# A change to a kernel

A Trainium2 kernel in raw Bass. Each change is traced through the code before it is run; then its result is given, and at the end why.

## The inputs

From the reference program:

~~~python
kernel_name = 'mk_seq_postln_d1_jaxref_r4_d54b74'
_drawn_inputs = setup_inputs
def setup_inputs(seed: int=0):
    np.random.seed(seed)
    _w = jnp.asarray
    def _L0_attn_setup():
        import jax, jax.numpy as jnp
        import numpy as np
        DIM = 256
        B, N = (8, 1024)
        EPS = 1e-06
        key = jax.random.key(seed)
        k1, k2, k3, k4 = jax.random.split(key, 4)
        x = jax.random.normal(k1, (B, N, DIM), dtype=jnp.float32)
        s = 1.0 / np.sqrt(DIM)
        W_qkv = jax.random.uniform(k2, (3 * DIM, DIM), jnp.float32, -s, s)
        W_out = jax.random.uniform(k3, (DIM, DIM), jnp.float32, -s, s)
        b_out = jax.random.uniform(k4, (DIM,), jnp.float32, -s, s)
        return {'x': x, 'W_qkv': W_qkv, 'W_out': W_out, 'b_out': b_out}
    _L0_attn_in = _L0_attn_setup()
    def _L0_ffn_setup():
        import jax, jax.numpy as jnp
        import numpy as np
        B, T, D, E, H, K = (4, 512, 256, 8, 512, 2)
        key = jax.random.key(seed)
        k0, k1, k2, k3 = jax.random.split(key, 4)
        x = jax.random.normal(k0, (B, T, D), dtype=jnp.float32)
        router_w = jax.random.normal(k1, (E, D), dtype=jnp.float32) * D ** (-0.5)
        w1 = jax.random.normal(k2, (E, D, H), dtype=jnp.float32) * D ** (-0.5)
        w2 = jax.random.normal(k3, (E, H, D), dtype=jnp.float32) * H ** (-0.5)
        return {'x': x, 'router_w': router_w, 'w1': w1, 'w2': w2}
    _L0_ffn_in = _L0_ffn_setup()
    _d = {'L0_attn_x': _L0_attn_in['x'], 'L0_attn_W_qkv': _L0_attn_in['W_qkv'], 'L0_attn_W_out': _L0_attn_in['W_out'], 'L0_attn_b_out': _L0_attn_in['b_out'], 'L0_ffn_router_w': _L0_ffn_in['router_w'], 'L0_ffn_w1': _L0_ffn_in['w1'], 'L0_ffn_w2': _L0_ffn_in['w2']}
    _x0 = _d['L0_attn_x']
    _d['L0_attn_x'] = jax.random.normal(jax.random.fold_in(jax.random.key(seed), 1), (2, 4096, 256), dtype=_x0.dtype)
    del _x0
    return _d
def setup_inputs(seed=0):
    import zlib
    import numpy as np
    out = dict(_drawn_inputs(seed))
    spreads = {}
    factors = {}
    for name, (base, spread) in spreads.items():
        noise = np.random.default_rng([zlib.crc32(name.encode()), seed]).standard_normal(out[name].shape)
        drawn = base * np.exp(spread * noise) if base else spread * noise
        out[name] = jnp.asarray(drawn.astype(out[name].dtype))
    for name, factor in factors.items():
        out[name] = (out[name] * factor).astype(out[name].dtype)
    return out
~~~

## The kernel

This version passes the check below. Parts that the changes do not touch are left out, as marked.

~~~python
import concourse.bass as bass
from concourse import mybir
from contextlib import ExitStack
def linear_attention_then_top2_experts(nc, x_in, w_qkv, w_out, b_out, router_w, w1_in, w2_in, out):
    f32, f16, bf16, i32 = mybir.dt.float32, mybir.dt.float16, mybir.dt.bfloat16, mybir.dt.int32
    ALU = mybir.AluOpType
    ACT = mybir.ActivationFunctionType
    AX = mybir.AxisListType
    ds = bass.ds
    P = 128
    B, T, D = x_in.shape
    E, _, H = w1_in.shape
    DC, HC = D // P, H // P
    NT = T // P
    GT = 4
    NG = NT // GT
# ... lines 17 to 21 left out
    ROW = D + 4
# ... lines 23 to 34 left out
    with ctx:
        def sb(name, shape, dt):
            return ctx.enter_context(nc.sbuf_tensor(name, shape, dt))
        def sem(name):
            return ctx.enter_context(nc.semaphore(name))
        X = sb("X", [P, B * NT, ROW], f32)
        XH = X[:, :, :].bitcast(f16)
# ... lines 42 to 69 left out
        BB = sb("BB", [P, D], f32)
# ... lines 71 to 92 left out
        KAP = sb("KAP", [P, E], f32)
        STW = STG[:, :, :].rearrange("p k w -> p (k w)")
        TN = NT * E
        TA = STW[:, 0:TN].rearrange("p (t e) -> p t e", e=E)
        TB = STW[:, TN:2 * TN].rearrange("p (t e) -> p t e", e=E)
        OH = STW[:, 2 * TN:4 * TN].rearrange("p (k t e) -> p k t e", k=2, e=E)
# ... lines 99 to 103 left out
        SMALL = sb("SMALL", [P, 12, NT], f32)
        MX, CM, SL, GA = SMALL[:, 0:2, :], SMALL[:, 2:4, :], SMALL[:, 4:6, :], SMALL[:, 6:12, :]
# ... lines 106 to 128 left out
            cut[0] += words
            return Qb[:, a:a + words]
        XG = region(8 * ROW).rearrange("p (j c) -> p j c", j=8)
        XGH = XG.bitcast(f16)
        XTF = region(2 * DC * P).bitcast(f16).rearrange("p (u s) -> p u s", u=2)
        RL = region(2 * H).rearrange("p (u h) -> p u h", u=2)
        H32 = region(2 * H).rearrange("p (u h) -> p u h", u=2)
        HHL = region(2 * H).bitcast(f16).rearrange("p (u s h) -> p u s h", u=2, s=2)
        YS = region(4 * D).rearrange("p (j d) -> p j d", j=4)
        C6 = region(4 * 6).rearrange("p (u d) -> p u d", u=4)
        CV = region(4 * 2).rearrange("p (u d) -> p u d", u=4)
        CW = region(4 * 8).rearrange("p (u d) -> p u d", u=4)
        YG = KS[:, :, :, :].rearrange("p u t d -> p (u t d)").rearrange("p (u k d) -> p u k d", u=4, k=2)
        SF = XTW[:, 0:4 * D].rearrange("p (u d) -> p u d", u=4)
# ... lines 143 to 150 stand in the diff
        s_raw, s_late, s_bias = sem("s_raw"), sem("s_late"), sem("s_bias")
        s_x = [sem(f"s_x{i}") for i in range(4)]
        s_w = [sem(f"s_w{i}") for i in range(2)]
        s_tail = sem("s_tail")
        const_done, pool_chain, setup_chain = sem("const_done"), sem("pool_chain"), sem("setup_chain")
        set_mm, set_ev = sem("set_mm"), sem("set_ev")
        xt_mm, xt_ev, k_mm, k_ev, q_mm, q_ev, kx_mm, b_add = (sem(n) for n in (
            "xt_mm", "xt_ev", "k_mm", "k_ev", "q_mm", "q_ev", "kx_mm", "b_add"))
        m_mm, m_ev = sem("m_mm"), sem("m_ev")
        w_max, w_all, w_scale, w_hi, w_lo, w_step = (sem(n) for n in ("w_max", "w_all", "w_scale", "w_hi", "w_lo", "w_step"))
        u_mm, z_step, x2_pair, x2_done, st_done, mv_done, var_rdy, sd_rdy, nw_step, rs_rdy, x1_rdy, hi_rdy, lo_rdy = (sem(n) for n in (
            "u_mm", "z_step", "x2_pair", "x2_done", "st_done", "mv_done", "var_rdy", "sd_rdy", "nw_step", "rs_rdy", "x1_rdy", "hi_rdy", "lo_rdy"))
        r_step, ex_in, ex_out, mask_rdy, cnt_mm, cnt_used, r_done = (sem(n) for n in (
            "r_step", "ex_in", "ex_out", "mask_rdy", "cnt_mm", "cnt_used", "r_done"))
        s_scat = [sem(f"s_scat{b}") for b in range(B)]
        s_g = [sem(f"s_g{i}") for i in range(4)]
        t_mm, t_ev, z_mm, z_ev, rt_mm, sq_ev, h_cp, h_ev, y_mm, y_ev, meta, meta_step = (sem(n) for n in (
            "t_mm", "t_ev", "z_mm", "z_ev", "rt_mm", "sq_ev", "h_cp", "h_ev", "y_mm", "y_ev", "meta", "meta_step"))
        s_y = [sem(f"s_y{i}") for i in range(4)]
        s_yg = [sem(f"s_yg{i}") for i in range(4)]
        s_o = [sem(f"s_o{i}") for i in range(4)]
        c_step, c_var, c_sd, cn_step, c_rs, c_out = (sem(n) for n in ("c_step", "c_var", "c_sd", "cn_step", "c_rs", "c_out"))
# ... lines 173 to 179 stand in the diff
        GAP_K2 = 5
        MIX = PAIRS // GAPS
        assert PAIRS == GAPS * MIX + 1
        def pairs_of(g):
            return range(min(GAPS * g, PAIRS), min(GAPS * (g + 1), PAIRS))
        def each_group(eng, body):
            body(0, 0)
            body(1, 1)
            with eng.Fori(1, NG // 2) as i:
                for u in range(2):
                    body(i * 2 + u, u)
        @block.sync
        def _(sp):
            sp.dma_start(RQK[:, :, :], w_qkv[0:2 * D, :].rearrange("(a p) d -> p a d", p=P)).then_inc(s_raw, 16)
            sp.dma_start(RR[:, :], router_w).then_inc(s_raw, 16)
            for g in range(2):
                sp.dma_start(X[:, g * GT:(g + 1) * GT, 0:D], xf[:, g * GT:(g + 1) * GT, :]).then_inc(s_x[g], 16)
            sp.dma_start(BCOL[:, :], b_out.rearrange("(c p) -> p c", p=P), allow_slow_non_contiguous=True).then_inc(s_bias, 16)
            sp.dma_start(BB[:, :], b_out.rearrange("(o d) -> o d", o=1).broadcast_to([P, D])).then_inc(s_bias, 16)
# ... lines 199 to 212 left out
            for g in range(2, 4):
                sp.dma_start(X[:, g * GT:(g + 1) * GT, 0:D], xf[:, g * GT:(g + 1) * GT, :]).then_inc(s_x[g], 16)
            def load_x(i):
                for k in range(4):
                    sp.wait_ge(s_x[k], i * 16)
                    gi = i * 4 + k
                    sp.dma_start(X[:, ds(gi * GT, GT), 0:D], xf[:, ds(gi * GT, GT), :]).then_inc(s_x[k], 16)
# ... lines 220 to 284 left out
        def _(pool):
# ... lines 286 to 296 left out
            nc.gpsimd.iota(REV[:], [[-1, E]], base=E, channel_multiplier=0, allow_small_or_imprecise_dtypes=True)
            nc.gpsimd.iota(TOK[:], [[P, B * NT]], base=0, channel_multiplier=1, allow_small_or_imprecise_dtypes=True)
            nc.gpsimd.iota(JROW[:], [[1, ST]], base=0, channel_multiplier=0, allow_small_or_imprecise_dtypes=True)
            nc.gpsimd.iota(PCOL[:], [[0, 1]], base=0, channel_multiplier=1,
                           allow_small_or_imprecise_dtypes=True).then_inc(const_done, 1)
            def add_bias(gi):
                pool.wait_ge(kx_mm, gi + 1)
                nc.gpsimd.tensor_tensor(X[:, gi * GT:(gi + 1) * GT, 0:D], X[:, gi * GT:(gi + 1) * GT, 0:D],
                                        BB[:, :].rearrange("p (o d) -> p o d", o=1).broadcast_to([P, GT, D]), ALU.add).then_inc(b_add, 1)
            for e in range(E):
                pool.wait_ge(w_max, e * 2 + 2)
                nc.gpsimd.partition_all_reduce(AMX[:, :], AM[:, :], P, bass.bass_isa.ReduceOp.absmax).then_inc(w_all, 1)
                add_bias(e)
            def low_part(g):
                pool.wait_ge(hi_rdy, g + 1)
                nc.gpsimd.tensor_tensor(XH[:, g * GT:(g + 1) * GT, D:2 * D], X1[:, g % 2, :, :],
                                        XH[:, g * GT:(g + 1) * GT, 0:D], ALU.subtract).then_inc(lo_rdy, 1)
            for g in range(MIX + 1):
                for p in pairs_of(g):
                    if p % 2 == 0 and p >= 2:
                        low_part(p // 2 - 1)
                if g == MIX:
                    low_part(NG - 1)
                add_bias(NG + g)
            def scatter_tile(b, t, k):
                nc.gpsimd.indirect_dma_start(
                    out=x_slots, out_offset=bass.IndirectOffsetOnAxis(ap=IDX[:, b, k, t:t + 1], axis=0),
                    in_=X[:, t + b * NT, :], in_offset=None).then_inc(s_scat[b], 16)
            def scatter_padding(b):
                for e in range(E):
                    nc.gpsimd.indirect_dma_start(
                        out=x_slots, out_offset=bass.IndirectOffsetOnAxis(ap=PIDX[:, b, e:e + 1], axis=0),
                        in_=PADROW[:, :], in_offset=None, bounds_check=NS * P - 1, oob_is_err=False).then_inc(s_scat[b], 16)
            def scatter_result(j, v):
                pool.wait_ge(y_ev, j + 1)
                nc.gpsimd.indirect_dma_start(
                    out=y_rows, out_offset=bass.IndirectOffsetOnAxis(ap=YID[:, j % 8, :], axis=0),
                    in_=YS[:, v, :], in_offset=None, bounds_check=last_row, oob_is_err=False).then_inc(s_y[v], 16)
            last_row = pool.to_reg(2 * B * T - 1)
            pool.wait_ge(s_tail, B * E * 16)
            pool.wait_ge(r_done, 1)
            scatter_padding(0)
# ... lines 339 to 347 stand in the diff
            scatter_padding(1)
            j = EARLY
# ... lines 350 to 356 stand in the diff
                scatter_result(j, j % 4)
                n = (j - (ST + E - 4)) // 2
                if j % 2 == 0 and 0 <= n < NT:
                    u = n % 4
                    pool.wait_ge(s_yg[u], 16 * (n // 4 + 1))
                    nc.gpsimd.tensor_tensor(YG[:, u, 0, :], YG[:, u, 0, :], YG[:, u, 1, :], ALU.add).then_inc(yg_step, 1)
                    pool.wait_ge(yg_step, 2 * n + 1)
                    nc.gpsimd.tensor_tensor(YG[:, u, 1, :], XH[:, n, 0:D], XH[:, n, D:2 * D], ALU.add).then_inc(yg_step, 1)
            for g in range(NG):
                y = YW[g // 4][:, g % 4, :, :, :]
                pool.wait_ge(s_yt[g % 2], 32 * (g // 2 + 1))
                nc.gpsimd.tensor_tensor(y[:, 0, :, :], y[:, 0, :, :], y[:, 1, :, :], ALU.add).then_inc(y_sum, 1)
        @block.tensor
        def _(pe):
# ... lines 371 to 404 left out
            def transpose_x(gi, k, first=False):
                pe.wait_ge(s_x[k], 16 * (gi // 4 + 1) if isinstance(gi, int) else (gi - k) * 4 + 16)
                for c in range(DC):
                    if not first:
                        pe.wait_ge(xt_ev, gi * 2 - 1 + c)
                    for t in range(GT):
                        last = nc.tensor.transpose(PS[:, c, t * P:(t + 1) * P],
                                                   X[:, ds(gi * GT + t, 1), c * P:(c + 1) * P].rearrange("p o c -> p (o c)"), ID[:])
                    last.then_inc(xt_mm, 1)
            def apply_pair(p):
                if p % GAPS:
                    pe.wait_ge(x2_pair, p)
                else:
                    pe.wait_ge(xt_ev, (NG + p // GAPS) * 2 + 4)
# ... lines 419 to 424 left out
            def project(gi, u, first=False, gap=lambda k: None):
                pe.wait_ge(xt_ev, gi * 2 + 2)
                for t in range(GT):
                    if not (first and t < 2):
                        pe.wait_ge(k_ev, gi * GT + (t - 1))
                    for c in range(DC):
                        last = nc.tensor.matmul(PS[:, 2 + t % 2, 0:DR], XT[:, u, c, t * P:(t + 1) * P], WKR[:, c, :],
                                                start=(c == 0), stop=(c == DC - 1))
                    last.then_inc(k_mm, 1)
                    if t % 2 == 1:
                        gap(t // 2)
                for m in range(DC):
                    if not first:
                        pe.wait_ge(q_ev, gi * 2 + (m - 1))
                    for c in range(DC):
                        last = nc.tensor.matmul(PS[:, 4 + m, :], WQT[:, c, m * P:(m + 1) * P], XT[:, u, c, :],
                                                start=(c == 0), stop=(c == DC - 1))
                    last.then_inc(q_mm, 1)
                    gap(2 + m)
                for t in range(GT):
                    pe.wait_ge(k_ev, gi * GT + (t + 1))
                    for m in range(DC):
                        last = nc.tensor.matmul(PS[:, 6 + m, 0:D + 2], KS[:, u, t, m * P:(m + 1) * P],
                                                X[:, ds(gi * GT + t, 1), 0:D + 2].rearrange("p o c -> p (o c)"),
                                                start=False, stop=False, skip_group_check=True)
                    if t == 1:
                        gap(4)
                last.then_inc(kx_mm, 1)
            def attention_sums(b):
                g0 = b * NG
                transpose_x(g0, 0, first=(b == 0))
                if b == 0:
                    pe.wait_ge(set_ev, 3)
                for m in range(DC):
                    nc.tensor.matmul(PS[:, 6 + m, 0:D + 2], ZERO[:, 0:P], ZERO[:, :], start=True, stop=False, skip_group_check=True)
                for g in range(g0, g0 + NG):
                    if g + 1 < g0 + NG:
                        if b == 1 and 1 <= g - g0 <= MIX + 1:
                            pe.wait_ge(x2_pair, pairs_of(g - g0 - 1)[-1] + 1)
                        if b == 1 and g - g0 == MIX + 2:
                            pe.wait_ge(cnt_used, 1)
                        transpose_x(g + 1, (g + 1) % 4)
                    if b == 1 and g - g0 <= MIX:
# ... lines 468 to 474 stand in the diff
                        project(g, g % 2, first=(g == 0))
                        if g == 0:
                            setup_after_0()
                        if g == 1:
                            setup_after_1()
                for m in range(DC):
                    last = nc.tensor.matmul(PS[:, 6 + m, 0:D + 2], ZERO[:, 0:P], ZERO[:, :], start=False, stop=True, skip_group_check=True)
                last.then_inc(m_mm, 1)
                pe.wait_ge(m_ev, 3 * b + 1)
                for m in range(DC):
                    for c in range(DC):
                        last = nc.tensor.transpose(PS[:, 0, c * D + m * P:c * D + (m + 1) * P], KXS[:, m, c * P:(c + 1) * P], ID[:])
                last.then_inc(m_mm, 1)
# ... lines 488 to 503 left out
            def count_slots(b):
                pe.wait_ge(mask_rdy, b + 1)
                if b == 0:
                    pe.wait_ge(xt_ev, (NG + MIX + 1) * 2 + 4)
                nc.tensor.matmul(PS[:, 0, COUNTS], UPPER[:], MK[:, :, :].rearrange("p e t -> p (e t)"), start=True, stop=True)
                nc.tensor.matmul(PS[:, 1, COUNTS], ONESB[:], MK[:, :, :].rearrange("p e t -> p (e t)"),
                                 start=True, stop=True).then_inc(cnt_mm, 1)
# ... lines 511 to 560 left out
            def step(s, k, w1, w2):
                known = isinstance(s, int)
                if known and s == COUNT_STEP + 1:
# ... lines 564 to 570 left out
                if known and s == COUNT_STEP:
                    pe.wait_ge(t_ev, s + 1)
                    count_slots(1)
                if not known or 0 <= s - 3 < NS:
                    second_product(s - 3, (k - 3) % 8, w2, first=known and s - 3 < 2)
            for i in range(PEEL // 8):
# ... lines 577 to 580 left out
            with pe.Fori(PEEL // 8, NS // 8) as i:
# ... lines 582 to 598 left out
        def _(act):
# ... lines 600 to 614 left out
            def norm_sqrt(gi):
                act.wait_ge(var_rdy, gi + 1)
                own = slice(gi % NG * GT, (gi % NG + 1) * GT)
                nc.scalar.activation(SD[:, own], VAR[:, own], ACT.Sqrt).then_inc(sd_rdy, 1)
            def norm_apply(gi):
# ... lines 620 to 623 left out
                for t in range(GT):
                    last = nc.scalar.activation(X1[:, u, t, :], X[:, gi * GT + t, 0:D],
                                                ACT.Identity, bias=NB[:, u, t:t + 1], scale=RS2[:, u, t:t + 1])
                last.then_inc(x1_rdy, 1)
                act.wait_ge(x1_rdy, gi + 1)
                nc.scalar.copy(XH[:, gi * GT:(gi + 1) * GT, 0:D], X1[:, u, :, :]).then_inc(hi_rdy, 1)
            def gate_exp(b):
                act.wait_ge(ex_in, b + 1)
                nc.scalar.activation(GA[:, 1, :], GA[:, 0, :], ACT.Exp).then_inc(ex_out, 1)
            sums_part(0, 0)
            sums_part(1, 1)
            expert_part(0)
            with act.Fori(1, NG // 2) as i:
                for u in range(2):
                    sums_part(i * 2 + u, u)
                    expert_part(i * 2 + (u - 1))
            expert_part(NG - 1)
            sums_part(NG, 0)
# ... lines 642 to 648 stand in the diff
                        norm_apply(p // 2 - 1)
                if g == MIX:
                    norm_apply(NG - 1)
                if g == MIX + 1:
                    gate_exp(0)
            norm_sqrt(NG)
            for g in range(1, NG):
                norm_sqrt(NG + g)
                norm_apply(NG + g - 1)
            norm_apply(2 * NG - 1)
            def act_relu(j, v):
                act.wait_ge(z_mm, j + 1)
                if not (isinstance(j, int) and j < 2):
                    act.wait_ge(rt_mm, j - 1)
# ... lines 663 to 690 left out
            for s in range(PEEL):
                act_step(s, s % 8)
                if s == COUNT_STEP:
                    gate_exp(1)
            with act.Fori(PEEL // 8, ST // 8 + 1) as i:
                for k in range(8):
                    act_step(i * 8 + k, k, pair=i * 4 + ((k - 3) // 2 + 1))
            def with_output(i, n, first=False):
                for k in range(8):
# ... lines 700 to 702 left out
                    elif not (first and k == 0):
# ... lines 704 to 723 left out
        def _(dve):
            V = nc.vector
            def bc(ap, shape):
                return ap.broadcast_to(shape)
            nc.vector.memset(ONESB[:], 1.0)
            nc.vector.memset(ONES[:], 1.0)
            nc.vector.memset(X[:, :, D:D + 1], 1.0)
            nc.vector.memset(X[:, :, D + 1:D + 2], 0.0)
# ... lines 732 to 746 left out
            V.tensor_copy(LB[:, 1, :, :], bc(BCOL[:, :].rearrange("p (c o) -> p c o", o=1), [P, DC, P])).then_inc(set_ev, 1)
# ... lines 748 to 756 left out
            def expert_max(e, k):
# ... lines 758 to 760 left out
                V.tensor_reduce(AM[:, k:k + 1], STG[:, k, :], AX.X, ALU.max, apply_absolute_value=True).then_inc(w_max, 1)
            def expert_scale(e):
# ... lines 763 to 773 left out
                V.tensor_scalar(SG[:, 0, :], SG[:, 1, :], 2.0 ** 14, None, ALU.mult).then_inc(w_scale, 1)
            def expert_low(e, k):
# ... lines 776 to 778 left out
                V.scalar_tensor_tensor(
# ... lines 780 to 782 left out
                    op0=ALU.mult, op1=ALU.subtract).then_inc(w_lo, 1)
# ... lines 784 to 794 left out
            def sums_part(gi, u, b, gap):
                first = isinstance(gi, int) and gi < 2
                for t in range(GT):
                    dve.wait_ge(k_mm, gi * GT + (t + 1))
                    if t == 0 and not first:
                        dve.wait_ge(kx_mm, gi - 1)
                    V.tensor_copy(XR[:, b, ds((gi - b * NG) * GT + t, 1), :].rearrange("p o e -> p (o e)"), PS[:, 2 + t % 2, D:DR])
                    V.tensor_scalar(KS[:, u, t, :], PS[:, 2 + t % 2, 0:D], 0.0, EPS, ALU.max, ALU.add).then_inc(k_ev, 1)
                    if t >= 1:
                        gap(gi, GAP_K2 if t == 2 else t // 2)
                for m in range(DC):
                    dve.wait_ge(q_mm, gi * 2 + (m + 1))
                    V.tensor_scalar(Q[:, m, ds((gi - b * NG) * (GT * P), GT * P)], PS[:, 4 + m, :], 0.0, EPS,
                                    ALU.max, ALU.add).then_inc(q_ev, 1)
                    gap(gi, 2 + m)
                gap(gi, 4)
# ... lines 811 to 818 left out
            def own_of(g):
                return slice(g * GT, (g + 1) * GT)
            def mean_var(gi, eps=EPS_LN):
# ... lines 822 to 827 left out
                V.tensor_scalar(VAR[:, own_of(g)], MV[:, u, :, 1:2].rearrange("p t o -> p (t o)"), eps, None,
                                ALU.add).then_inc(var_rdy, 1)
            def pair_stats(p):
                dve.wait_ge(x2_pair, p + 1)
                for t in (2 * p, 2 * p + 1):
                    last = V.bn_stats(ST6[:, p // 2 % 2, t % GT, :], X[:, t, 0:D])
                if p % 2 == 1:
                    last.then_inc(st_done, 1)
            def residual_pair(p):
                v = p % 2
                dve.wait_ge(u_mm, 2 * p + 2)
                V.tensor_scalar(ZT[:, v, 0:2], PS[:, 0:2, DEN:DEN + 1].rearrange("p t o -> p (t o)"), EPS, None, ALU.add).then_inc(z_step, 1)
# ... lines 840 to 842 left out
                dve.wait_ge(b_add, p // 2 + 1)
                V.tensor_tensor(LG[:, 2 * p:2 * p + 2, :], PS[:, 0:2, D:DR],
                                bc(ZR[:, v, 0:2].rearrange("p (t o) -> p t o", o=1), [P, 2, E]), ALU.mult)
                for k in range(2):
                    x = X[:, 2 * p + k, 0:D]
                    last = V.scalar_tensor_tensor(out=x, in0=PS[:, k, 0:D], scalar=ZR[:, v, k:k + 1], in1=x,
                                                  op0=ALU.mult, op1=ALU.add)
                last.then_inc(x2_pair, 1)
                if v == 0 and p >= 2:
                    inverse_std(0, p // 2 - 1, beside=lambda t: pair_stats(p) if t == 0 else None)
                else:
                    pair_stats(p)
                if v == 1:
                    mean_var(p // 2)
            def residual_group(g):
                gi, u = NG + g, g % 2
                dve.wait_ge(u_mm, gi * GT + GT)
                V.tensor_scalar(ZT[:, u, :], PS[:, 4 * u:4 * u + GT, DEN:DEN + 1].rearrange("p t o -> p (t o)"), EPS, None,
                                ALU.add).then_inc(z_step, 1)
                if g >= 3:
                    low_part(gi - 3)
# ... lines 864 to 870 stand in the diff
                    x = X[:, gi * GT + t, 0:D]
                    last = V.scalar_tensor_tensor(out=x, in0=PS[:, 4 * u + t, 0:D], scalar=ZR[:, u, t:t + 1], in1=x,
                                                  op0=ALU.mult, op1=ALU.add)
                last.then_inc(x2_done, 1)
                def stats(t):
                    dve.wait_ge(x2_done, g + 1)
                    last = V.bn_stats(ST6[:, u, t, :], X[:, gi * GT + t, 0:D])
                    if t == GT - 1:
                        last.then_inc(st_done, 1)
                if g == 0:
                    for t in range(GT):
                        stats(t)
                else:
                    inverse_std(1, g - 1, beside=stats)
                mean_var(gi)
            def inverse_std(b, g, scale=XS, beside=lambda t: None):
                gi, u = b * NG + g, g % 2
                own = own_of(g)
                n = [gi * 5]
                def then(ins, t=None):
                    ins.then_inc(nw_step, 1)
                    n[0] += 1
                    if t is not None:
                        beside(t)
                    dve.wait_ge(nw_step, n[0])
                dve.wait_ge(sd_rdy, gi + 1)
                then(V.reciprocal(NW[:, 0, :], SD[:, own]), 0)
                then(V.tensor_tensor(NW[:, 1, :], NW[:, 0, :], NW[:, 0, :], ALU.mult), 1)
                then(V.tensor_tensor(NW[:, 2, :], NW[:, 1, :], VAR[:, own], ALU.mult), 2)
                then(V.tensor_scalar(NW[:, 3, :], NW[:, 2, :], -0.5, 1.5, ALU.mult, ALU.add), 3)
                if b < B:
                    V.tensor_copy(MEAN[:, own], MV[:, u, :, 0:1].rearrange("p t o -> p (t o)"))
                    V.tensor_tensor(RSTD[:, own], NW[:, 0, :], NW[:, 3, :], ALU.mult)
                then(V.scalar_tensor_tensor(out=RS2[:, u, :], in0=NW[:, 0, :], scalar=scale, in1=NW[:, 3, :],
                                            op0=ALU.mult, op1=ALU.mult))
                V.scalar_tensor_tensor(out=NB[:, u, :], in0=RS2[:, u, :], scalar=-1.0,
                                       in1=MV[:, u, :, 0:1].rearrange("p t o -> p (t o)"),
                                       op0=ALU.mult, op1=ALU.mult).then_inc(rs_rdy, 1)
            def low_part(gi):
                dve.wait_ge(hi_rdy, gi + 1)
                own = slice(gi * GT, (gi + 1) * GT)
                V.tensor_tensor(XH[:, own, D:2 * D], X1[:, gi % 2, :, :], XH[:, own, 0:D], ALU.subtract).then_inc(lo_rdy, 1)
            TE = [P, NT, E]
            r_n = [0]
            def then(ins):
                ins.then_inc(r_step, 1)
                r_n[0] += 1
                dve.wait_ge(r_step, r_n[0])
            def over_t(row):
                return bc(row.rearrange("p (o e) -> p o e", o=1), TE)
            def over_e(col):
                return bc(col.rearrange("p (t o) -> p t o", o=1), TE)
            def flat(a):
                return a.rearrange("p e t -> p (e t)")
            def gate_scales():
                V.scalar_tensor_tensor(out=KAP[:, :], in0=P2[:, :, 0:1].rearrange("p e o -> p (e o)"), scalar=XS * 2.0 ** -10,
                                       in1=P2[:, :, 0:1].rearrange("p e o -> p (e o)"), op0=ALU.mult, op1=ALU.mult).then_inc(kap_step, 1)
# ... lines 928 to 945 stand in the diff
                    then(V.scalar_tensor_tensor(out=TA[:, :, :], in0=OH[:, 0, :, :], scalar=-3.0e38, in1=TA[:, :, :],
                                                op0=ALU.mult, op1=ALU.add))
                else:
                    V.tensor_tensor(MK[:, :, :].rearrange("p e t -> p t e"), OH[:, 0, :, :], OH[:, 1, :, :], ALU.add).then_inc(mask_rdy, 1)
                    V.tensor_tensor(GA[:, 0, :], MX[:, 1, :], MX[:, 0, :], ALU.subtract).then_inc(ex_in, 1)
            start_e = SX[:, :, 0:1].rearrange("p e o -> p (e o)")
            def route_counts(b):
                dve.wait_ge(lo_rdy, (b + 1) * NG)
                dve.wait_ge(cnt_mm, b + 1)
                then(V.tensor_tensor_scan(flat(SI[:, :, :]), ONES[:, :], PS[:, 1, COUNTS], 0.0, ALU.mult, ALU.add))
                then(V.tensor_tensor(flat(SX[:, :, :]), flat(SI[:, :, :]), PS[:, 1, COUNTS], ALU.subtract))
# ... lines 957 to 963 stand in the diff
                then(V.tensor_tensor_scan(TBI[:, :], ONES[:, 0:E], NTL[:, :], 0.0, ALU.mult, ALU.add))
                then(V.tensor_tensor(TBX[:, :], TBI[:, :], NTL[:, :], ALU.subtract))
# ... lines 966 to 998 stand in the diff
                V.tensor_copy(field(0), TOK[:, rows])
# ... lines 1000 to 1005 stand in the diff
                g = gi - NG
                if k == GAP_K2:
                    return
                if g <= MIX and k < len(pairs_of(g)):
                    residual_pair(pairs_of(g)[k])
# ... lines 1011 to 1030 stand in the diff
                    dve.wait_ge(z_mm, j - 1)
                V.tensor_copy(XTF[:, v % 2, :], PS16[:, v % 2, 0:2 * D]).then_inc(t_ev, 1)
            def pair_meta(q, v):
                j = 2 * v
                if not (isinstance(q, int) and q < 4):
                    dve.wait_ge(y_ev, q * 2 - 2)
                V.tensor_tensor(MT[:, 0, :], XG[:, j:j + 2, D + 1:D + 2].rearrange("p j o -> p (j o)"), EIDF[:, ds(q * 2, 2)],
                                ALU.not_equal).then_inc(meta_step, 1)
                dve.wait_ge(meta_step, q * 2 + 1)
                V.scalar_tensor_tensor(out=YID[:, j:j + 2, :].rearrange("p j o -> p (j o)"), in0=MT[:, 0, :], scalar=float(B * T),
                                       in1=XG[:, j:j + 2, D:D + 1].rearrange("p j o -> p (j o)"), op0=ALU.mult, op1=ALU.add)
                V.tensor_tensor(MT[:, 1, :], MT[:, 0, :], XG[:, j:j + 2, D + 3:D + 4].rearrange("p j o -> p (j o)"),
                                ALU.mult).then_inc(meta_step, 1)
                dve.wait_ge(meta_step, q * 2 + 2)
                V.tensor_tensor(GATE[:, j:j + 2], MT[:, 1, :], XG[:, j:j + 2, D + 2:D + 3].rearrange("p j o -> p (j o)"),
                                ALU.add).then_inc(meta, 1)
# ... lines 1047 to 1062 left out
            def sum_rows(n, u):
# ... lines 1064 to 1067 left out
                V.tensor_tensor(SF[:, u, :], YG[:, u, 0, :], YG[:, u, 1, :], ALU.add).then_inc(c_step, 1)
# ... lines 1069 to 1074 left out
                V.tensor_scalar(CW[:, u, 0:1], CV[:, u, 1:2], EPS_LN * XS * XS, None, ALU.add).then_inc(c_var, 1)
            def sum_scale(n, u):
                c = n * 5
                def w(k):
                    return CW[:, u, k:k + 1]
                dve.wait_ge(c_sd, n + 1)
                dve.wait_ge(c_var, n + 1)
                V.reciprocal(w(2), w(1)).then_inc(cn_step, 1)
                dve.wait_ge(cn_step, c + 1)
                V.tensor_tensor(w(3), w(2), w(2), ALU.mult).then_inc(cn_step, 1)
                dve.wait_ge(cn_step, c + 2)
                V.tensor_tensor(w(4), w(3), w(0), ALU.mult).then_inc(cn_step, 1)
                dve.wait_ge(cn_step, c + 3)
                V.tensor_scalar(w(5), w(4), -0.5, 1.5, ALU.mult, ALU.add).then_inc(cn_step, 1)
                dve.wait_ge(cn_step, c + 4)
# ... lines 1090 to 1106 stand in the diff
            def with_output(i, n):
                for k in range(8):
                    dve_step(i * 8 + k, k, pair=i * 4 + k // 2)
                    (sum_rows if k % 2 == 0 else sum_scale)(n + k // 2, k // 2)
            with_output(ST // 8 + 1, 0)
            with dve.Fori(1, NT // 4) as i:
                with_output(i + (ST // 8 + 1), i * 4)
            for s in range(NS, NS + 3):
                dve_step(s, s % 8)
            def out_stats(g):
                gi, u = B * NG + g, g % 2
                for t in range(GT):
                    dve.wait_ge(o_mm, g * GT + t + 1)
                    last = V.bn_stats(ST6[:, u, t, :], PS[:, 4 * u + t, 0:D])
# ... lines 1121 to 1143 left out
~~~

## The check

Each version is built for the chip and then run in the instruction-level simulator with its race detector on. The run must end, and the outputs must be finite and agree with the reference within bounds. A version can fail by a data race, a semaphore race, a deadlock, NaN or inf, wrong values, a read of memory that it has not written, or a refusal by the build. The simulator fills memory that was never written with NaN and refuses most reads of bytes that still belong to an earlier tile.

## Change 1, to the kernel above

~~~diff
--- before.py
+++ after.py
@@ -143,8 +143,8 @@
         OF = XTW[:, 4 * D:8 * D].rearrange("p (u d) -> p u d", u=4)
         assert cut[0] <= DC * T
         YW = [w.bitcast(f32).rearrange("p (g k t d) -> p g k t d", g=NG // 2, k=2, t=GT) for w in (W1f, W2f)]
-        PEEL = 16
-        COUNT_STEP = 7
+        PEEL = 24
+        COUNT_STEP = 8
         PS = ctx.enter_context(nc.psum_tensor("PS", [P, 8, 512], f32))
         PS16 = PS[:, :, :].bitcast(f16)
         COUNTS = slice(512 - E * NT, 512)
@@ -173,7 +173,7 @@
         s_yt = [sem(f"s_yt{i}") for i in range(2)]
         s_ot = [sem(f"s_ot{i}") for i in range(2)]
         yg_step, y_sum, o_mm = sem("yg_step"), sem("y_sum"), sem("o_mm")
-        kap_step = sem("kap_step")
+        kap_step, b_own = sem("kap_step"), sem("b_own")
         block = ctx.enter_context(nc.Block())
         PAIRS = NT // 2
         GAPS = 5
@@ -339,9 +339,7 @@
             for t in range(NT):
                 for k in range(2):
                     scatter_tile(0, t, k)
-                if t % 6 == 1 and t // 6 < NG - MIX - 1:
-                    add_bias(NG + MIX + 1 + t // 6)
-            EARLY = 8
+            EARLY = 14
             for j in range(EARLY):
                 scatter_result(j, j % 4)
             pool.wait_ge(r_done, 2)
@@ -350,7 +348,7 @@
             for t in range(NT):
                 for k in range(2):
                     scatter_tile(1, t, k)
-                for k in range(2 - t % 2):
+                for k in range(2 if t % 4 == 3 else 1):
                     scatter_result(j, j % 4)
                     j += 1
             for j in range(j, NS):
@@ -468,7 +466,7 @@
                         own = pairs_of(g - g0)
                         project(g, g % 2, gap=lambda k: apply_pair(own[k]) if k < len(own) else None)
                     elif b == 1 and g - g0 == MIX + 1:
-                        project(g, g % 2, gap=lambda k: count_slots(0) if k == 0 else None)
+                        project(g, g % 2, gap=lambda k: count_slots(0) if k == 1 else None)
                     else:
                         if g in (1, 2):
                             pe.wait_ge(set_ev, 3 + 2 * g)
@@ -642,7 +640,7 @@
             for g in range(NG):
                 if g + 1 < NG:
                     sums_part(NG + g + 1, (g + 1) % 2)
-                for p in pairs_of(g):
+                for p in range(max(GAPS * g - 1, 0), min(GAPS * (g + 1) - 1, PAIRS)):
                     if p % 2 == 1:
                         norm_sqrt(p // 2)
                     elif p >= 2:
@@ -864,7 +862,10 @@
                 dve.wait_ge(z_step, 2 * PAIRS + g * 2 + 1)
                 V.reciprocal(ZR[:, u, :], ZT[:, u, :]).then_inc(z_step, 1)
                 dve.wait_ge(z_step, 2 * PAIRS + g * 2 + 2)
-                dve.wait_ge(b_add, gi + 1)
+                if gi <= NG + MIX:
+                    dve.wait_ge(b_add, gi + 1)
+                else:
+                    dve.wait_ge(b_own, gi - NG - MIX)
                 V.tensor_tensor(LG[:, own_of(g), :], PS[:, 4 * u:4 * u + GT, D:DR],
                                 bc(ZR[:, u, :].rearrange("p (t o) -> p t o", o=1), [P, GT, E]), ALU.mult)
                 for t in range(GT):
@@ -928,18 +929,20 @@
                 dve.wait_ge(kap_step, 1)
                 V.tensor_tensor(KAP[:, :], KAP[:, :], P2[:, :, 1:2].rearrange("p e o -> p (e o)"), ALU.mult).then_inc(kap_step, 1)
                 dve.wait_ge(kap_step, 2)
-            def route_logits(b):
+            def route_logits_a(b):
                 dve.wait_ge(rs_rdy, (b + 1) * NG)
                 dve.wait_ge(lo_rdy, (b + 1) * NG - 1)
                 then(V.tensor_tensor(TA[:, :, :], LG[:, :, :], XR[:, b, :, :], ALU.add))
                 then(V.tensor_tensor(TA[:, :, :], TA[:, :, :], over_t(SRBR[:, 1, :]), ALU.add))
+            def route_logits_b(b):
                 then(V.tensor_tensor(TB[:, :, :], over_e(MEAN[:, :]), over_t(SRBR[:, 0, :]), ALU.mult))
                 then(V.tensor_tensor(TA[:, :, :], TA[:, :, :], TB[:, :, :], ALU.subtract))
                 then(V.tensor_tensor(TA[:, :, :], TA[:, :, :], over_e(RSTD[:, :]), ALU.mult))
-            def route_choice(k):
+            def route_choice_a(k):
                 then(V.tensor_reduce(MX[:, k, :], TA[:, :, :], AX.X, ALU.max))
                 then(V.tensor_tensor(TB[:, :, :], TA[:, :, :], over_e(MX[:, k, :]), ALU.is_equal))
                 then(V.tensor_tensor(TB[:, :, :], TB[:, :, :], over_t(REV[:, :]), ALU.mult))
+            def route_choice_b(k):
                 then(V.tensor_reduce(CM[:, k, :], TB[:, :, :], AX.X, ALU.max))
                 then(V.tensor_tensor(OH[:, k, :, :], over_t(REV[:, :]), over_e(CM[:, k, :]), ALU.is_equal))
                 if k == 0:
@@ -957,7 +960,7 @@
                 V.tensor_copy(SE[:, :], start_e)
                 then(V.tensor_tensor(CNT[:, :], SI[:, :, NT - 1:NT].rearrange("p e o -> p (e o)"), start_e, ALU.subtract))
                 V.tensor_tensor(flat(SX[:, :, :]), flat(SX[:, :, :]), PS[:, 0, COUNTS], ALU.add).then_inc(cnt_used, 1)
-            def route_slots(b):
+            def route_slots_a(b):
                 then(V.tensor_scalar(CI[:, :], CNT[:, :], float(P - 1), None, ALU.add))
                 then(V.tensor_scalar(CI[:, :], CI[:, :], 7, None, ALU.arith_shift_right))
                 then(V.tensor_copy(NTL[:, :], CI[:, :]))
@@ -966,33 +969,38 @@
                 then(V.tensor_scalar(PD[:, 0, :], TBX[:, :], float(P), float(b * ST * P), ALU.mult, ALU.add))
                 then(V.tensor_tensor(OFF[:, :], PD[:, 0, :], SE[:, :], ALU.subtract))
                 dve.wait_ge(cnt_used, b + 1)
+            def route_slots_b(b):
                 then(V.tensor_tensor(TB[:, :, :], SX[:, :, :].rearrange("p e t -> p t e"), over_t(OFF[:, :]), ALU.add))
-                for k in range(2):
-                    then(V.tensor_tensor(TA[:, :, :], TB[:, :, :], OH[:, k, :, :], ALU.mult))
-                    then(V.tensor_reduce(SL[:, k, :], TA[:, :, :], AX.X, ALU.add))
+                then(V.tensor_tensor(TA[:, :, :], TB[:, :, :], OH[:, 0, :, :], ALU.mult))
+                then(V.tensor_reduce(SL[:, 0, :], TA[:, :, :], AX.X, ALU.add))
+            def route_slots_c(b):
+                then(V.tensor_tensor(TA[:, :, :], TB[:, :, :], OH[:, 1, :, :], ALU.mult))
+                then(V.tensor_reduce(SL[:, 1, :], TA[:, :, :], AX.X, ALU.add))
                 V.tensor_copy(IDX[:, b, :, :], SL[:, :, :])
-            def route_tables(b):
+            def route_tables_a(b):
                 then(V.tensor_tensor(PD[:, 1, :], CNT[:, :], PD[:, 0, :], ALU.add))
                 then(V.tensor_scalar(PD[:, 1, :], PD[:, 1, :], PCOL[:, 0:1], None, ALU.add))
                 then(V.scalar_tensor_tensor(out=PD[:, 2, :], in0=NTL[:, :], scalar=float(P), in1=PD[:, 0, :],
                                             op0=ALU.mult, op1=ALU.add))
                 then(V.tensor_tensor(PD[:, 2, :], PD[:, 1, :], PD[:, 2, :], ALU.is_ge))
                 V.scalar_tensor_tensor(out=PIDX[:, b, :], in0=PD[:, 2, :], scalar=FAR, in1=PD[:, 1, :], op0=ALU.mult, op1=ALU.add)
+            def route_tables_b(b):
                 then(V.tensor_tensor(CMP[:, :, :], bc(JROW[:, :].rearrange("p (j o) -> p j o", o=1), [P, ST, E]),
                                      bc(TBX[:, :].rearrange("p (o e) -> p o e", o=1), [P, ST, E]), ALU.is_ge))
                 own = slice(b * ST, (b + 1) * ST)
                 then(V.tensor_reduce(EIDF[:, own], CMP[:, :, :], AX.X, ALU.add))
                 then(V.tensor_scalar(EIDF[:, own], EIDF[:, own], -1.0, None, ALU.add))
                 then(V.tensor_scalar(EID[:, own], EIDF[:, own], float(EW), None, ALU.mult))
-            def route_gates(b):
+            def route_gates_a(b):
                 dve.wait_ge(ex_out, b + 1)
                 then(V.tensor_scalar(GA[:, 2, :], GA[:, 1, :], 1.0, None, ALU.add))
                 then(V.reciprocal(GA[:, 3, :], GA[:, 2, :]))
                 then(V.tensor_tensor(GA[:, 4, :], GA[:, 3, :], GA[:, 1, :], ALU.mult))
-                for k in range(2):
-                    then(V.tensor_tensor(TA[:, :, :], OH[:, k, :, :], over_t(KAP[:, :]), ALU.mult))
-                    then(V.tensor_reduce(SL[:, k, :], TA[:, :, :], AX.X, ALU.add))
-                    then(V.tensor_tensor(GA[:, 3 + k, :], GA[:, 3 + k, :], SL[:, k, :], ALU.mult))
+            def route_gates_b(k):
+                then(V.tensor_tensor(TA[:, :, :], OH[:, k, :, :], over_t(KAP[:, :]), ALU.mult))
+                then(V.tensor_reduce(SL[:, k, :], TA[:, :, :], AX.X, ALU.add))
+                then(V.tensor_tensor(GA[:, 3 + k, :], GA[:, 3 + k, :], SL[:, k, :], ALU.mult))
+            def route_rows(b):
                 rows = slice(b * NT, (b + 1) * NT)
                 def field(k):
                     return X[:, rows, D + k:D + k + 1].rearrange("p t o -> p (t o)")
@@ -1000,6 +1008,11 @@
                 V.tensor_scalar(field(1), CM[:, 0, :], -1.0, float(E), ALU.mult, ALU.add)
                 V.tensor_copy(field(2), GA[:, 3, :])
                 V.tensor_tensor(field(3), GA[:, 4, :], GA[:, 3, :], ALU.subtract).then_inc(r_done, 1)
+            def add_bias(gi):
+                dve.wait_ge(kx_mm, gi + 1)
+                own = slice(gi * GT, (gi + 1) * GT)
+                V.tensor_tensor(X[:, own, 0:D], X[:, own, 0:D],
+                                bc(BB[:, :].rearrange("p (o d) -> p o d", o=1), [P, GT, D]), ALU.add).then_inc(b_own, 1)
             each_group(dve, lambda gi, u: sums_part(gi, u, 0, expert_gap))
             make_m(0)
             def beside_sums(gi, k):
@@ -1011,20 +1024,38 @@
                 elif g == MIX and k == 1:
                     gate_scales()
                     inverse_std(0, NG - 1)
+                    route_logits_a(0)
+                    route_logits_b(0)
                 elif g == MIX and k == 2:
-                    route_logits(0)
-                elif g == MIX:
-                    route_choice(k - 3)
-                elif g == MIX + 1 and k < 4:
-                    (route_counts, route_slots, route_tables, route_gates)[k](0)
+                    route_choice_a(0)
+                    route_choice_b(0)
+                elif g == MIX and k == 3:
+                    route_choice_a(1)
+                elif g == MIX + 1 and k == 0:
+                    route_choice_b(1)
+                elif g == MIX + 1 and k == 1:
+                    route_counts(0)
+                    route_slots_a(0)
+                    route_slots_b(0)
+                elif g == MIX + 1 and k == 2:
+                    route_slots_c(0)
+                    route_tables_a(0)
+                    route_tables_b(0)
+                elif g == MIX + 1 and k == 3:
+                    route_gates_a(0)
+                    route_gates_b(0)
+                    route_gates_b(1)
+                    route_rows(0)
+                elif g > MIX + 1 and k == 2:
+                    add_bias(gi - 1)
             for g in range(NG):
                 sums_part(NG + g, g % 2, 1, beside_sums)
             make_m(1)
+            add_bias(2 * NG - 1)
             for g in range(NG):
                 residual_group(g)
             low_part(2 * NG - 3)
             inverse_std(1, NG - 1)
-            low_part(2 * NG - 2)
             def rows_out(j, v, first=False):
                 dve.wait_ge(t_mm, j + 1)
                 if not first:
@@ -1090,17 +1121,36 @@
                 V.tensor_tensor(w(6), w(2), w(5), ALU.mult).then_inc(cn_step, 1)
                 dve.wait_ge(cn_step, c + 5)
                 V.scalar_tensor_tensor(out=w(7), in0=w(6), scalar=-1.0, in1=CV[:, u, 0:1], op0=ALU.mult, op1=ALU.mult).then_inc(c_rs, 1)
-            low_part(2 * NG - 1)
             for s in range(PEEL):
                 dve_step(s, s % 8)
-                if s == COUNT_STEP - 4:
-                    route_logits(1)
-                if s in (COUNT_STEP - 3, COUNT_STEP - 2):
-                    route_choice(s - (COUNT_STEP - 3))
-                if s == COUNT_STEP:
+                if s in (0, 1):
+                    low_part(2 * NG - 2 + s)
+                elif s == 2:
+                    route_logits_a(1)
+                elif s == 3:
+                    route_logits_b(1)
+                elif s in (4, 6):
+                    route_choice_a(s // 2 - 2)
+                elif s in (5, 7):
+                    route_choice_b(s // 2 - 2)
+                elif s == COUNT_STEP:
                     route_counts(1)
-                if COUNT_STEP < s <= COUNT_STEP + 3:
-                    (route_slots, route_tables, route_gates)[s - COUNT_STEP - 1](1)
+                elif s == COUNT_STEP + 1:
+                    route_slots_a(1)
+                elif s == COUNT_STEP + 2:
+                    route_slots_b(1)
+                elif s == COUNT_STEP + 3:
+                    route_slots_c(1)
+                elif s == COUNT_STEP + 4:
+                    route_tables_a(1)
+                elif s == COUNT_STEP + 5:
+                    route_tables_b(1)
+                elif s == COUNT_STEP + 6:
+                    route_gates_a(1)
+                elif s in (COUNT_STEP + 7, COUNT_STEP + 8):
+                    route_gates_b(s - (COUNT_STEP + 7))
+                    if s == COUNT_STEP + 8:
+                        route_rows(1)
             with dve.Fori(PEEL // 8, ST // 8 + 1) as i:
                 for k in range(8):
                     dve_step(i * 8 + k, k, pair=i * 4 + k // 2)
~~~

### Trace

1. Hunks in order.
- `PEEL` 16→24, `COUNT_STEP` 7→8.
- New semaphore `b_own`.
- Pool: the add_bias calls for groups 12..15 are removed, `EARLY` 8→14, and the interleave of `scatter_result` changes.
- PE: `count_slots(0)` moves from gap 0 to gap 1 (PS banks 0 and 1, `cnt_mm`).
- ACT: pair ranges shift by one pair against `sums_part`.
- DVE residual: waits `b_add` or `b_own`.
- DVE routing functions are split (TA, TB, SL, GA, IDX, PIDX, EID).
- DVE gets its own `add_bias` on X.
- `beside_sums` places the pieces, and `low_part(14)` and `low_part(15)` move into steps 0 and 1.
- The PEEL loop spreads the routing of batch 1 over steps 2..16.

2. Constants. NT=32, NG=8, PAIRS=16, MIX=3. The line defining ST is left out; 2·NT+E=72 fits `with_output(ST // 8 + 1, 0)`, whose last trip is 17, so NS=144. PEEL=24 gives loops starting at 3, which stay below ST/8+1=10 and NS/8=18. All tails use multiples of 8.

3. Bias counts. Pool keeps add_bias(0..7) and then `add_bias(NG + g)` for g=0..3, so b_add ends at 12. Residual groups gi=8..11 wait for 9..12, which is reachable. DVE: `g > MIX + 1 and k == 2` gives g=5,6,7, hence gi=13,14,15 and add_bias(12), (13), (14). After make_m(1) comes add_bias(15). b_own reaches 4, and `gi - NG - MIX` asks for 1..4. The sets match.

4. Could the DVE bias write race with PE reads of X? `add_bias(gi - 1)` waits kx_mm ≥ gi, so the last reader of group gi-1, the kx matmul, is complete, and its transposes preceded it on PE. Can that wait block? At k=2, DVE has already waited q_mm of group gi, which PE issues after kx of gi-1. No block. The later read in the residual is ordered by `dve.wait_ge(b_own, ...)`.

5. Is BB loaded when DVE first reads it? Any DVE wait on s_bias stands in lines left out. However, `residual_pair` does `dve.wait_ge(b_add, p // 2 + 1)`, and Pool's add already reads BB. DVE passes this before group 12, so the load is ordered transitively through Pool. Both SBUF inputs start at partition 0, so the quadrant hazard the Trainium skill describes for VectorE does not arise.

6. ACT ranges. g=0: 0..3; g=1: 4..8; g=2: 9..13; g=3: 14,15; g≥4: empty. All 16 pairs appear once, in unchanged order. Does `sums_part` now stand before something it depends on? sums_part(10) needs transpose_x(10), which PE issues after x2_pair ≥ 5. DVE increments x2_pair in residual_pair(4) before its inverse_std(0,1), and that one's sd_rdy 2 comes from p=3, still in g=0. For g=2: sums_part(11) needs x2_pair 10, and norm_sqrt(4) at p=9 follows; its consumer is inverse_std(0,4) in residual_pair(10), later. For g=3: sums_part(12) needs x2_pair 15, whose pair 14 needs only norm_sqrt(6), at p=13 in g=2. No cycle.
RS2 slot reuse: norm_apply(g-2) still precedes norm_sqrt(g) on ACT, and DVE waits sd_rdy g+1, so the overwrite is ordered.

7. Pool in that phase: low_part(1) waits hi_rdy 2, now later, and so delays add_bias(8). No pair waits b_add above 8, so only residual groups see it.

8. Batch 0 routing. At g=3, k=1: inverse_std(0,7) needs sd_rdy 8 from p=15 after sums_part(12), whose transposes precede project(11). `route_logits_a(0)` waits lo_rdy 7; Pool's low_part(6) needs norm_apply(6), which follows sums_part(12). Reachable. MEAN and RSTD precede RS2, which is waited through nw_step, and rs_rdy 8 follows.

9. Gap 1 at group 12. DVE, after t=1 (k_ev 50), runs route_choice_b(1), giving mask_rdy 1 and ex_in 1. PE issues t=3 after k_ev 50, then gap(1): count_slots(0) waits mask_rdy 1 and xt_ev 28. ACT's sums_part(13) gives 28 before gate_exp(0). DVE needs k_mm 51 and 52, both issued before the count, and at gap 1 waits cnt_mm 1. No loop forms. Banks 0 and 1 were drained by xt_ev 28, and transpose_x(14) waits cnt_used 1, so there is no bank collision.

10. Splits. The DVE skill text says its pipeline drain does not protect a same-engine read after write, so each cut is examined. route_slots_a keeps `dve.wait_ge(cnt_used, b + 1)` before SX is read. slots_b ends in `then`, gates_a ends in `then` on GA[4], and gates_b(k) multiplies GA[3+k] under `then`. In slots_c the IDX copy reads an SL that was waited, and SL is rewritten only several waits later. route_rows reads waited GA and CM. `r_n` follows program order, so its values stay consistent.

11. Batch 1 steps. low_part(14) at 0 and low_part(15) at 1, logits at 2 and 3 (lo_rdy 15 reached at step 0), choices at 4..7, mask_rdy 2 and ex_in 2 at step 7. route_counts(1) at 8 has lo_rdy 16. ACT's gate_exp(1) at step 8 waits ex_in 2, which is earlier. Could ACT be stuck on low_part(14)? X1 has two slots, so norm_apply(15) needs low_part(13), which is done before inverse_std(1,7). The exact wait line is left out, but DVE reaches low_part(14) after step 0 only.

12. PE at step 8: waits t_ev 9, then count_slots(1), then second_product(5). DVE's step 8 may run pair_meta(4), whose wait is y_ev ≥ 6, i.e. tile 5. If that wait preceded `rows_out(8)`, PE would need t_ev 9 while DVE needed tile 5: a cycle that COUNT_STEP=7 avoided, since q=3 has no wait. The body of dve_step is left out, so its order is unseen. If t_ev comes first, or meta runs at odd steps, PE passes and y_ev 6 follows. Not decided by printed lines.

13. Banks at step 8: t_ev 9 means tile 8 (bank 0) and tile 7 (bank 1) are both read, so the count may write. The guard at `s == COUNT_STEP + 1` has its body left out but still follows the constant.

14. Pool. 14 early results need y_ev 14 (tile 13). r_done 2 now comes after dve_step(16), which needs y_ev 13 (tile 12). Evicting tile 13 into YS slot 1 needs the scatter of tile 9, inside the 14 early ones. Eight would have allowed only tiles up to 11, so EARLY matches. Conversely y_ev 14 needs PE step 16 but no r_done. Next: 8·(1+1+1+2)=40 results, so j=14..53, and the tail starts at 54, before ST+E-4=76 where the yg work starts. The slot ring j%4 and the YID ring j%8 keep every j once. Batch 1 rows are first gathered for tile 72, while y_ev 54 needs about step 56, so no cycle.

15. Weighing: the printed lines show no fault. The riskiest new access is DVE's write of X in add_bias, closed by `dve.wait_ge(kx_mm, gi + 1)` and, for its reader, the b_own wait. The remaining risk is the unseen order inside dve_step at step 8, which would show as a deadlock. The forecast is a pass.

Verdict before the run: it passes the check (chance of passing: 81 in 100).

### Result

The version passed the check.

## Why change 1 passed

A near version failed with a data race:

~~~text
RaceCondition: Single-core race (core 0)
READ(X) without proper synchronization with prior op WRITE(X) which is Pool instruction #62, but this READ is only synchronized with Pool instructions through #60.
Prior Instruction I-537 :  PL TensorTensor wait:S[kx_mm]>=13 out=[dt.float32@X_set+12480:[[16640, 128], [260, 4], [1, 256]]] in=[dt.float32@X_set+12480:[[16640, 128], [260, 4], [1, 256]], dt.float32@BB_set:[[256, 128], [0, 4], [1, 256]]] op=AluOpType.add  update:S[b_add]++1
[cut]
~~~

From that version to this one:

~~~diff
--- before.py
+++ after.py
@@ -174,5 +174,5 @@
         s_ot = [sem(f"s_ot{i}") for i in range(2)]
         yg_step, y_sum, o_mm = sem("yg_step"), sem("y_sum"), sem("o_mm")
-        kap_step = sem("kap_step")
+        kap_step, b_own = sem("kap_step"), sem("b_own")
         block = ctx.enter_context(nc.Block())
         PAIRS = NT // 2
@@ -312,5 +312,5 @@
                 nc.gpsimd.tensor_tensor(XH[:, g * GT:(g + 1) * GT, D:2 * D], X1[:, g % 2, :, :],
                                         XH[:, g * GT:(g + 1) * GT, 0:D], ALU.subtract).then_inc(lo_rdy, 1)
-            for g in range(MIX + 2):
+            for g in range(MIX + 1):
                 for p in pairs_of(g):
                     if p % 2 == 0 and p >= 2:
@@ -863,5 +863,8 @@
                 V.reciprocal(ZR[:, u, :], ZT[:, u, :]).then_inc(z_step, 1)
                 dve.wait_ge(z_step, 2 * PAIRS + g * 2 + 2)
-                dve.wait_ge(b_add, gi + 1)
+                if gi <= NG + MIX:
+                    dve.wait_ge(b_add, gi + 1)
+                else:
+                    dve.wait_ge(b_own, gi - NG - MIX)
                 V.tensor_tensor(LG[:, own_of(g), :], PS[:, 4 * u:4 * u + GT, D:DR],
                                 bc(ZR[:, u, :].rearrange("p (t o) -> p t o", o=1), [P, GT, E]), ALU.mult)
@@ -1010,5 +1013,5 @@
                 own = slice(gi * GT, (gi + 1) * GT)
                 V.tensor_tensor(X[:, own, 0:D], X[:, own, 0:D],
-                                bc(BB[:, :].rearrange("p (o d) -> p o d", o=1), [P, GT, D]), ALU.add).then_inc(b_add, 1)
+                                bc(BB[:, :].rearrange("p (o d) -> p o d", o=1), [P, GT, D]), ALU.add).then_inc(b_own, 1)
             each_group(dve, lambda gi, u: sums_part(gi, u, 0, expert_gap))
             make_m(0)
~~~

The place that could most easily break is bias ownership. The change gives four groups of X to the Vector engine while Pool keeps the others. Pool runs `for g in range(MIX + 1)` with `add_bias(NG + g)`, so it ends at group 11. The Vector calls are `add_bias(gi - 1)` for gi=13..15, then `add_bias(2 * NG - 1)`: groups 12 to 15. The sets are disjoint. Each count has one producer: `b_add` reaches 12, `b_own` reaches 4.

The near version had `range(MIX + 2)`, so Pool also ran group 12. The message names it: wait `S[kx_mm]>=13`, and offset 12480 = 48 rows of 260, the first row of group 12. The Vector `add_bias(12)` waits only on `kx_mm`, which orders the matmul, not Pool's add. "Only synchronized with Pool instructions through #60" fits the earlier `lo_rdy` wait in `route_counts(0)`: Pool issues `low_part(7)`, then `add_bias(11)`, then `add_bias(12)`. The reader is not printed; it is likely that Vector add. Both engines also incremented `b_add` there, 13 + 4 = 17 times, so a wait for 13 did not say whose add had finished. A doubled bias on group 12 follows from the code, not run. The rule comes from the message and the code: a read needs a wait that covers the other engine's write.

On a chip. No chip run of this version is shown, and a pass in the simulator leaves that open.

The trace in hindsight. The forecast was right. Step 3 decided it: Pool's groups end at 11, the Vector groups are 12 to 15, and the counts 12 and 4 recount correctly. Step 4 closes the order against PE's reads. Step 12 rested on the left-out body of `dve_step`; the simulated run ended, so its cycle at step 8 does not occur there. Step 2 took ST from a left-out line, step 5 had no view of a Vector wait on `s_bias`, and step 11 leaned on an unseen wait in `norm_apply`; the pass is consistent with all three. Step 3 only says "The sets match"; it does not spell out that an overlap of one group would be a race.

To carry over. When part of an in-place update moves from one engine to another, list the index set each engine covers and check that the sets are disjoint and complete. Then check that each reader waits on the semaphore of the engine that wrote its group.
